# A change to a kernel

A Trainium2 kernel in raw Bass. Each change is traced through the code before it is run; then its result is given, and at the end why.

## The inputs

From the reference program:

~~~python
kernel_name = 'mk_prb_d1_jaxref_r8_3d8673'
~~~

The reference program's inputs, by name, type and shape:

~~~text
L0_attn_x: float32 [2, 1024, 256]
L0_attn_qkv_w: float32 [16, 48]
L0_attn_conv_w0: float32 [8, 1, 3, 3]
L0_attn_conv_b0: float32 [8]
L0_attn_conv_w1: float32 [8, 1, 3, 3]
L0_attn_conv_b1: float32 [8]
L0_attn_proj_w: float32 [16, 16]
L0_attn_proj_b: float32 [16]
L0_attn_ln_w: float32 [16]
L0_attn_ln_b: float32 [16]
L0_ffn_gate_weight: float32 [16, 256]
L0_ffn_e_score_correction_bias: float32 [16]
L0_ffn_gate_proj: float32 [16, 176, 256]
L0_ffn_up_proj: float32 [16, 176, 256]
L0_ffn_down_proj: float32 [16, 256, 176]
L0_ffn_shared_gate_w: float32 [352, 256]
L0_ffn_shared_up_w: float32 [352, 256]
L0_ffn_shared_down_w: float32 [256, 352]
~~~

## The kernel

This version passes the check below. Parts that the changes do not touch are left out, as marked.

~~~python
from contextlib import ExitStack
import concourse.bass as bass
from concourse import mybir
F32 = mybir.dt.float32
F32R = mybir.dt.float32r
I32 = mybir.dt.int32
ALU = mybir.AluOpType
ACT = mybir.ActivationFunctionType
AX = mybir.AxisListType
P = 128
B = 2
ROWS = 1024
H = 256
KT = H // P
T = B * ROWS
C = 16
TOK = H // C
WIN = 8
HD = C // 2
NE = 16
TOP = 6
I = 176
HALF = I // 2
SI = 2 * I
NBLK = 4
BT = T // NBLK
TILES = BT // P
SHARED = -(-SI // P)
UNITS = SHARED * NBLK
UP = 2 * KT * P
WTILE = UP + H
LN_EPS = 1e-5
COMBO = 3 * HD * P
NT = T * TOP // P + NE - 1
RT = NT + 1
KEEP = 8
REC = KT * 2 * I + 2 * H
XW = H + NE
RING = 7
LEAD = 4
LANES = 6
FLIGHT_AHEAD, FLIGHT = 2, 3
PACED = 40
YRING = 4
WINDOW_OPS = (41, 41, 41, 41)
AHEAD = 11
SENT_BY = 32
MARKS = (5, 9, 12, 14, 15, 16)
PARTS = 7
READY = {0: MARKS[0] * TOP, MARKS[0] * TOP - NE + 1: MARKS[1] * TOP, MARKS[1] * TOP - NE + 1: TOK * TOP}
DONE = {first: min(mark * TOP + NE - 1, NT) for first, mark in zip((0,) + MARKS[1:], MARKS[1:])}
C_QKV, C_PROJ, C_GATE = 0, 3 * C, 4 * C
C_ROW = C_GATE + KT * NE
R_BIAS, R_LNW, R_LNB, R_PB, R_CW, R_CB = 0, NE, NE + C, NE + 2 * C, NE + 3 * C, NE + 3 * C + 6 * HD
CONSTS = C_ROW + R_CB + 1
WARM_UP, KEEP_WARM = 22, 10
VISITS = C // 2
SHARED_NORMS = range(4, VISITS)
LTS = 4
ROWS_AT = 6
QKV_JOBS = B * WIN * 2
EARLY_JOBS = QKV_JOBS // 2
FIRST_JOBS = 6
LO_POOL = 2
SILS = 3
ROUTE_PLAN = {-1: 23, 0: 1, 1: 18, 2: 14, 3: 12, 4: 12}
HEADS_PLAN = {7: 1, 8: 2, 9: 2, 10: 1, 11: 1}
TAIL = NE - 2
XCHUNKS = ((0, 4), (4, 10), (10, 16))
OUT_CHUNKS = ((0, 4), (4, 8), (8, 12), (12, 15), (15, 16))
ATTX_AT = {40: ((0, 0),), 41: ((0, 1),), 42: ((0, 2),), 43: ((0, 3),), 44: ((1, 0),), 45: ((1, 1),), 46: ((1, 2),), 47: ((1, 3),),
           65: ((2, 0),), 66: ((2, 1),), 67: ((2, 2),), 68: ((2, 3),), 84: ((3, 0), (3, 1)), 85: ((3, 2), (3, 3))}
TRANSPOSES_AT = {50: (0,), 51: (1,), 52: (2,), 53: (3,), 54: (4,), 55: (5,), 56: (6,), 57: (7,),
                 87: (8, 9), 88: (10, 11), 89: (12, 13), 90: (14, 15)}
XN_AT = 87
XN_OUT_AT = 32
FULL = T * TOP // P
PADS_AT = 2
PROJECTIONS_AT = {91 + j: (j,) for j in range(8)}
PROJECTION_WEIGHTS_AT = range(85, 89)
NORM_AT = 100
GROUPS = ((0, 3), (3, 6), (6, 9), (9, 12), (12, 14), (14, 15), (15, 16))
WIDE = 3
FETCHES = tuple((first, last, k) for first, last in GROUPS for k in range(TOP))
FEW, PLACES = 4, 7
ADD_AT = {}
for _n in range(24):
    ADD_AT.setdefault(76 + 14 * _n // 9, []).append(_n)
def place_of(n):
    return n % FEW if n < 2 * FEW else n % PLACES
def before_at(n):
    return next((m for m in range(n - 1, -1, -1) if place_of(m) == place_of(n)), None)
def fetched(n):
    return sum(last - first for first, last, _ in (FETCHES[m] for m in range(n + 1) if place_of(m) == place_of(n)))
def quota_until(t):
    return min(sum(WINDOW_OPS) - AHEAD, 7 * min(t, SENT_BY) // 4 + (19 * max(t - SENT_BY, 0) + 9) // 10)
def attention_quota(t):
    return quota_until(t + 1) - quota_until(t)
def late_jobs(s):
    if s not in range(5):
        return (), (), ()
    n = FIRST_JOBS + 2 * s
    return (n,), (), (n + 1,)
def on_vector(n):
    return n >= EARLY_JOBS and n % 4 == 3
def job(n):
    if n < EARLY_JOBS:
        return 0, n // 2, n % 2
    return 1, n % WIN, (n - EARLY_JOBS) // WIN
class Tally:
    def __init__(self):
        self.n = 0
    def add(self, k=1):
        self.n += k
    def value(self):
        return self.n
def build(nc, x, wall, wexp, consts, out):
    ctx = ExitStack()
    with ctx:
        cursor = [16512]
        def at(name, shape, dt=F32, offset=None):
            size = 4
            for n in shape[1:]:
                size *= n
            if offset is None:
                offset = cursor[0]
                cursor[0] += -(-size // 32) * 32
            return nc.alloc_sbuf_tensor_at(name, shape, dt, offset=offset)
        def sem(name):
            return ctx.enter_context(nc.semaphore(name))
        xn_dram = nc.dram_tensor("xn_dram", [T, H], F32).ap()
        xs_dram = nc.dram_tensor("xs_dram", [(NT + 1) * P, XW], F32).ap()
        y_dram = nc.dram_tensor("y_dram", [NT * P, H], F32).ap()
        yacc = at("yacc", [P, TOK * H])
        prod_at = cursor[0]
        prod = at("prod", [P, 2, HD * P])
        upto_c = at("upto_c", [P, NE, TOK], F32R, prod_at + 1792 * 4)
        sc = at("sc", [P, HD * P])
        cst = at("cst", [P, CONSTS])
        ident = at("ident", [P, P])
# ... lines 141 to 144 left out
        expo = at("expo", [P, 8])
        idle = at("idle", [P, 1])
        gw = at("gw", [P, KT, 2 * NE], F32R)
        lane_f = at("lane_f", [P, 1])
        slot_i = at("slot_i", [P, KEEP * TOK], I32)
        w_row = at("w_row", [1, RT], I32)
        e_row = at("e_row", [1, RT], I32)
        pad_row = at("pad_row", [1, NE], I32)
        blk_at = cursor[0]
        blk_hi = at("blk_hi", [P, 3 * C * WIN], F32R)
        blk_lo = at("blk_lo", [P, 3 * C * WIN], F32R)
        spare = at("spare", [P, WIDE * H], F32, blk_at)
        assert cursor[0] == blk_at + 4 * WIDE * H
        q_at = cursor[0]
        qkv = at("qkv", [P, 2 * B * COMBO])
# ... lines 160 to 176 left out
        y_s = at("y_s", [P, YRING, H])
# ... lines 178 to 197 left out
        both = at("both", [2 * NE, NE])
        tri = at("tri", [P, P], F32R)
        all1 = at("all1", [P, P], F32R)
        selm = at("selm", [P, TOK * NE], F32R)
        ediag = at("ediag", [P, P], F32R)
        whole = at("whole", [P, (len(MARKS) + 1) * NE], I32)
        assert cursor[0] <= after_w, cursor[0] - after_w
        cursor[0] = after_w
        assert cursor[0] <= 229344, cursor[0]
        guA = [ctx.enter_context(nc.psum_tensor(f"gate{i}", [P, BT], F32)) for i in range(2)]
        guB = [ctx.enter_context(nc.psum_tensor(f"up{i}", [P, BT], F32)) for i in range(2)]
        ps_y = ctx.enter_context(nc.psum_tensor("ps_y", [P, TILES * H], F32))
        misc = [ctx.enter_context(nc.psum_tensor(f"misc{i}", [P, 512], F32)) for i in range(2)]
# ... lines 211 to 213 left out
        xn_in, out_sp, out_act, w_in, tail_in = sem("xn_in"), sem("out_sp"), sem("out_act"), sem("w_in"), sem("tail_in")
        raw_in = [sem(f"raw_in{i}") for i in range(SHARED)]
        sent = [sem(f"sent{i}") for i in range(LANES)]
        xg_in = [sem(f"xg_in{i}") for i in range(RING)]
        put = [sem(f"put{i}") for i in range(YRING)]
        got = [sem(f"got{i}") for i in range(PLACES)]
        added = sem("added")
        masks, zeros, gen, stat = sem("masks"), sem("zeros"), sem("gen"), sem("stat")
        rstd_ok, shift_ok, xn_ok, xn_odd = sem("rstd_ok"), sem("shift_ok"), sem("xn_ok"), sem("xn_odd")
        proj_ok, gw_ok, blk_ok, tp, hi_ok, lo_ok = sem("proj_ok"), sem("gw_ok"), sem("blk_ok"), sem("tp"), sem("hi_ok"), sem("lo_ok")
        lt_ps, lt_sb, both_ok, logit_ps, sig_ok = sem("lt_ps"), sem("lt_sb"), sem("both_ok"), sem("logit_ps"), sem("sig_ok")
        qkv_ps, qkv_ok, qkv_odd = sem("qkv_ps"), sem("qkv_ok"), sem("qkv_odd")
        tables, tri_ok, sel_ok, prefix_ps, ediag_ok, erow_ps, rows_ok = (
# ... lines 227 to 231 left out
        d_ok, y_ok = sem("d_ok"), sem("y_ok")
        first_ps, second_ps, xt_sb, gate_ok, mid_ok, it_sb, y_sb = (
            sem("first_ps"), sem("second_ps"), sem("xt_sb"), sem("gate_ok"), sem("mid_ok"), sem("it_sb"), sem("y_sb"))
# ... lines 235 to 243 left out
        Z = qkv[:, 4096:8192]
        xn2 = qkv[:, 8192:12288]
        SC, VAL, PAIR, GS, GR, BEAT, EIGHT, SUM, ONE, TWO = 0, 256, 512, 896, 960, 1024, 1280, 1408, 1536, 1792
        MORE, SAME, COUNT = 512, 768, 1024
        prodf = prod[:, :, :].rearrange("p a b -> p (a b)")
        def area(a, n):
            return prodf[:, a:a + n]
        def ce(a):
            return area(a, 256).rearrange("p (c e) -> p c e", e=NE)
        def lane_runs():
            return [(slice(32 * a + b, 32 * a + 32, 2), b, slice(a, 64, 4)) for a in range(4) for b in range(B)]
        def by_lane(table, b, r):
            return table[ROWS * b:ROWS * (b + 1), :].rearrange("(c r) w -> r c w", c=C)[r]
        places = [gat[:, i, :] for i in range(FEW - 1)] + [spare[:, :], sc[:, 0:WIDE * H]] + [prod[:, i, H:H + WIDE * H] for i in range(2)]
        def bank(n):
            return (misc[1][:, :], ps_y[:, 0:2 * H], ps_y[:, 2 * H:4 * H])[n % 3]
        def normed(engine, n):
            both = sum(m in SHARED_NORMS for m in range(n + 1))
            engine.wait_ge(xn_ok, 2 * (n + 1) - both)
            if n in SHARED_NORMS:
                engine.wait_ge(xn_odd, both)
        def lt_bank(n):
            return (guA[0], guA[1], guB[0], guB[1])[n % LTS][0:2 * NE, 0:2 * P]
        def job_bank(n):
            if FIRST_JOBS <= n < EARLY_JOBS:
                return misc[1][:, :]
            if n < FIRST_JOBS:
                return (misc[1][:, :], ps_y[:, 0:2 * H], ps_y[:, 2 * H:4 * H])[n % 3]
            return (misc[1][:, :], misc[0][:, :], ps_y[:, 0:2 * H], ps_y[:, 2 * H:4 * H])[n % 4]
        def qkv_home(bt, i, jh, br):
            c0 = (bt * 2 + br) * COMBO
            home = qkv[:, c0:c0 + COMBO].rearrange("p (t d k) -> p t d k", t=3, d=HD)
            if br == 0:
                return home[:, :, :, i * 16 + jh * 8:i * 16 + jh * 8 + 8]
            return home.rearrange("p t d (j i) -> p i t d j", i=WIN)[:, i, :, :, jh * 8:jh * 8 + 8]
        def rounds(t, later):
            return t + later + 3
        def landed(engine, lanes, n):
            for i, lane in enumerate(lanes):
                if len(range(i, n, LANES)):
                    engine.wait_ge(lane, 16 * len(range(i, n, LANES)))
        def zero_tiles(engine, t0, t1, done):
            engine.dma_start(xs_dram[t0 * P:t1 * P, :].rearrange("(t p) w -> p t w", p=P),
                             zrow[:, :].unsqueeze(1).to_broadcast([P, t1 - t0, XW])).then_inc(done, 16)
        def zero_pads(engine, queue, quads):
            engine.wait_ge(pads_ok, 1)
            engine.wait_ge(tail_zeros, 16)
            regs = [engine.alloc_register(f"pad_at{quads[0]}_{i}") for i in range(4)]
            for e in quads:
                queue.load(regs, pad_row[0:1, e:e + 4])
                for reg in regs:
                    row0 = queue.snap(reg, min_val=0, max_val=NT * P)
                    engine.dma_start(xs_dram[bass.ds(row0, P), :], zrow[:, :]).then_inc(pad_zeros, 16)
        def zeros_left(engine):
            engine.wait_ge(tail_zeros, 16)
            engine.wait_ge(pad_zeros, 16 * NE)
        def load_x(engine, n, b_of):
            c0, c1 = XCHUNKS[n]
            for run, b, r in lane_runs():
                if b == b_of:
                    engine.dma_start(yacc[run, c0 * H:c1 * H].rearrange("p (c w) -> p c w", w=H),
                                     x[b].rearrange("(c r) w -> r c w", c=C)[r, c0:c1, :]).then_inc(x_in[n], 16)
        def store_out(engine, i, b, done):
            c0, c1 = OUT_CHUNKS[i]
            engine.wait_ge(norm_ok, (c1 - 1) // TILES + 1)
            engine.wait_ge(added, TOP * sum(first < c1 for first, _ in GROUPS))
            for run, b_of, r in lane_runs():
                if b_of == b:
                    engine.dma_start(out[b].rearrange("(c r) w -> r c w", c=C)[r, c0:c1, :],
                                     yacc[run, c0 * H:c1 * H].rearrange("p (c w) -> p c w", w=H)).then_inc(done, 16)
        block = ctx.enter_context(nc.Block())
        @block.sync
        def _(sp):
            for n in range(len(XCHUNKS)):
                load_x(sp, n, 0)
                if n == 1:
                    sp.dma_start(cst[:, :], consts).then_inc(cst_in, 16)
            for m in range(SHARED):
                sp.dma_start(raw[:, m, :], wall[m]).then_inc(raw_in[m], 16)
            sp.wait_ge(zeros, 1)
            zero_tiles(sp, FULL, NT + 1, tail_zeros)
            for e in range(TAIL):
                sp.dma_start(wrec[:, e * REC:(e + 1) * REC], wexp[:, e * REC:(e + 1) * REC]).then_inc(w_in, 16)
            zero_pads(sp, nc.sync, range(0, NE // 2, 4))
            sp.wait_ge(d_ok, UNITS)
            sp.wait_ge(erow_ps, 1)
            sp.wait_ge(rows_ok, 2)
            sp.wait_ge(weights_ok, 1)
            sp.wait_ge(m_ok, UNITS)
            sp.dma_start(wrec[:, TAIL * REC:], wexp[:, TAIL * REC:]).then_inc(tail_in, 16)
            sp.wait_ge(qkv_ps, QKV_JOBS - WIN)
            def load_tile(t):
                if t in READY:
                    landed(sp, sent, READY[t])
                if t >= RING:
                    sp.wait_ge(mid_ok, t - RING + 1)
                sp.dma_start(xg[:, t % RING, :], xs_dram[t * P:(t + 1) * P, :]).then_inc(xg_in[t % RING], 16)
            def store_tile(t):
                sp.wait_ge(y_sb, t + 1)
                sp.dma_start(y_dram[t * P:(t + 1) * P, :], y_s[:, t % YRING, :]).then_inc(put[t % YRING], 16)
            for t in range(LEAD):
                load_tile(t)
            for t in range(NT + 3):
                if t + LEAD < NT:
                    load_tile(t + LEAD)
                if t >= 3:
                    store_tile(t - 3)
                if t - XN_OUT_AT in range(2 * 4):
                    run, b, r = lane_runs()[t - XN_OUT_AT]
                    sp.dma_start(by_lane(xn_dram, b, r), xw[run, :, 0:H]).then_inc(xn_out, 16)
                if XN_AT <= t < XN_AT + 2 * 4:
                    sp.wait_ge(attx_ok, 16)
                    sp.wait_ge(xn_out, 16 * 8)
                    run, b, r = lane_runs()[t - XN_AT]
                    sp.dma_start(xn2[run, :], xn_dram[ROWS * b:ROWS * (b + 1), :].rearrange("(k m) w -> k (m w)", m=TOK)[r]
                                 ).then_inc(xn_in, 16)
            for i in range(len(OUT_CHUNKS)):
                store_out(sp, i, 0, out_sp)
            sp.wait_ge(out_sp, 16 * 4 * len(OUT_CHUNKS))
            for i in range(YRING):
                sp.wait_ge(put[i], 16 * len(range(i, NT, YRING)))
        @block.gpsimd
        def _(pool):
            nc.gpsimd.memset(ident[:, :], 0.0).then_inc(gen, 1)
            nc.gpsimd.memset(mask8[:, :], 1.0).then_inc(gen, 1)
            nc.gpsimd.memset(expo[:, :], -0.5).then_inc(gen, 1)
            nc.gpsimd.memset(zrow[:, :], 0.0).then_inc(zeros, 1)
# ... lines 371 to 378 left out
            def power(q):
                c0, c1 = XCHUNKS[q]
                pool.wait_ge(stat, q + 1)
                nc.gpsimd.tensor_tensor(rstd[:, c0:c1], mv[:, c0:c1, 1], expo[:, 0:c1 - c0], ALU.pow).then_inc(rstd_ok, 1)
                pool.wait_ge(rstd_ok, q + 1)
                nc.gpsimd.tensor_tensor(mv[:, c0:c1, 0], mv[:, c0:c1, 0], rstd[:, c0:c1], ALU.mult).then_inc(shift_ok, 1)
            def split_lo(m):
                pool.wait_ge(wsplit_hi, m + 1)
                nc.gpsimd.tensor_tensor(w_lo[:, m, :], raw[:, m, :], w_hi[:, m, :].bitcast(F32), ALU.subtract
                                        ).then_inc(wsplit_lo, 1)
            def split_hi(m):
                pool.wait_ge(raw_in[m], 16)
                nc.gpsimd.tensor_copy(w_hi[:, m, :], raw[:, m, :]).then_inc(wsplit_hi, 1)
            def lo(u):
                pool.wait_ge(ihi_ok, u + 1)
                nc.gpsimd.tensor_tensor(in_lo[:, u % SILS, :], sil[:, u % SILS, :], in_hi[:, u % 2, :].bitcast(F32), ALU.subtract
                                        ).then_inc(ilo_ok, 1)
# ... lines 396 to 409 left out
            for u in range(LO_POOL):
                lo(u)
            pool.wait_ge(pad_zeros, 16 * NE)
            normed(pool, VISITS - 1)
            pool.wait_ge(weights_ok, 1)
            for n in range(TOK * TOP):
                c, k = divmod(n, TOP)
                if n % (4 * TOP) == 0:
                    pool.wait_ge(slots_ok, c // 4 + 1)
                landed_one = n - (FLIGHT_AHEAD if n < PACED else FLIGHT)
                if landed_one >= 0:
                    pool.wait_ge(sent[landed_one % LANES], 16 * (landed_one // LANES + 1))
                if (n - PACED) * 3 // 5 > 0:
                    pool.wait_ge(mid_ok, (n - PACED) * 3 // 5)
                o = c * KEEP + k
                nc.gpsimd.indirect_dma_start(xs_dram[0:DONE[max(d for d in DONE if d <= c)] * P, :],
                                             bass.IndirectOffsetOnAxis(slot_i[:, o:o + 1], 0), xw[:, c, :], None
                                             ).then_inc(sent[n % LANES], 16)
            def stored(c):
                for i in range(YRING):
                    pool.wait_ge(put[i], 16 * len(range(i, DONE[c], YRING)))
            for n, (first, last, k) in enumerate(FETCHES):
                if k == 0 and first in DONE:
                    stored(first)
                if before_at(n) is not None:
                    pool.wait_ge(added, before_at(n) + 1)
                elif n >= FEW:
                    pool.wait_ge(att_ok, 2 * B)
                for c in range(first, last):
                    o, there = c * KEEP + k, (c - first) * H
                    nc.gpsimd.indirect_dma_start(places[place_of(n)][:, there:there + H], None,
                                                 y_dram[0:DONE[max(d for d in DONE if d <= first)] * P, :],
                                                 bass.IndirectOffsetOnAxis(slot_i[:, o:o + 1], 0)).then_inc(got[place_of(n)], 16)
        @block.scalar
        def _(act):
            def split_hi(m):
                act.wait_ge(raw_in[m], 16)
                nc.scalar.activation(w_hi[:, m, :], raw[:, m, :], ACT.Copy).then_inc(wsplit_hi, 1)
            def norm(n):
                act.wait_ge(shift_ok, [q for q in range(len(XCHUNKS)) if XCHUNKS[q][0] <= 2 * n][-1] + 1)
                for c in (2 * n,) if n in SHARED_NORMS else (2 * n, 2 * n + 1):
                    nc.scalar.activation(xw[:, c, 0:H], yacc[:, c * H:(c + 1) * H], ACT.Identity, bias=mv[:, c, 0:1],
                                         scale=rstd[:, c:c + 1]).then_inc(xn_ok, 1)
            def high(n):
                act.wait_ge(tp, n + 1)
                nc.scalar.activation(xT_hi[:, :, 2 * n * P:(2 * n + 2) * P].rearrange("p k (c l) -> p c k l", c=2),
                                     bank(n).rearrange("p (c k l) -> p c k l", c=2, k=KT), ACT.Copy).then_inc(hi_ok, 1)
            def logits_out(n):
                act.wait_ge(lt_ps, n + 1)
                if n >= LTS:
                    act.wait_ge(logit_ps, n - LTS + 1)
                nc.scalar.activation(lt[:, n % LTS, :], lt_bank(n), ACT.Copy).then_inc(lt_sb, 1)
            def qkv_store(n):
                bt, i, jh = job(n)
                act.wait_ge(qkv_ps, n + 1)
                src = job_bank(n)[:, 0:3 * C * WIN].rearrange("p (t r d j) -> p r t d j", t=3, r=2, j=WIN)
                for br in range(2):
                    last = nc.scalar.activation(qkv_home(bt, i, jh, br), src[:, br], ACT.Copy)
                last.then_inc(qkv_ok, 1)
            def exponentials(b):
                act.wait_ge(sub_ok, b + 1)
                nc.scalar.activation(sc[:, :], sc[:, :], ACT.Exp, scale=HD ** -0.5).then_inc(exp_ok, 1)
            def silu(u):
                act.wait_ge(g_ps, u + 1)
                if u >= SILS:
                    act.wait_ge(d_ok, u - SILS + 1)
                nc.scalar.activation(sil[:, u % SILS, :], guA[u % 2][:, :], ACT.Silu).then_inc(sil_ok, 1)
            def hi(u):
                if u >= 2:
                    act.wait_ge(d_ok, u - 1)
                act.wait_ge(m_ok, u + 1)
                nc.scalar.activation(in_hi[:, u % 2, :], sil[:, u % SILS, :], ACT.Copy).then_inc(ihi_ok, 1)
# ... lines 482 to 520 left out
            def columns(t):
                if t - 3 in EXP_AT:
                    act.wait_ge(xt_sb, t)
                act.wait_ge(second_ps, rounds(t, -2))
                nc.scalar.activation(xgT[:, t % 2, :], guB[t % 2][:, 0:H], ACT.Copy).then_inc(xt_sb, 1)
            def gate(t):
                act.wait_ge(first_ps, t + 1)
                if t >= 2:
                    act.wait_ge(mid_ok, t - 1)
                nc.scalar.activation(gate_s[:, t % 2, :], guA[t % 2][:, 0:I], ACT.Silu).then_inc(gate_ok, 1)
            def middle(t):
                if t in EXP_AT:
                    act.wait_ge(it_sb, t)
                act.wait_ge(first_ps, t + 3)
                nc.scalar.activation(interT[:, t % 2, :], ps_y[0:HALF, t % 2 * 2 * H + H:(t % 2 + 1) * 2 * H], ACT.Copy).then_inc(it_sb, 1)
            def result(t):
                if t + 2 in EXP_AT and t:
                    act.wait_ge(y_sb, t)
                act.wait_ge(second_ps, rounds(t, 3))
                if t >= YRING:
                    act.wait_ge(put[t % YRING], 16 * (t // YRING))
                elif t == 0:
                    act.wait_ge(qkv_ps, QKV_JOBS)
                nc.scalar.activation(y_s[:, t % YRING, :], ps_y[:, t % 2 * 2 * H:t % 2 * 2 * H + H], ACT.Copy).then_inc(y_sb, 1)
# ... lines 545 to 595 left out
        def _(pe):
# ... lines 597 to 599 left out
            def transposes(n):
                if n >= 3:
                    pe.wait_ge(lo_ok, n - 2)
                normed(pe, n)
                for i in range(2):
                    for k in range(KT):
                        o = (i * KT + k) * P
                        last = nc.tensor.transpose(bank(n)[:, o:o + P], xw[:, 2 * n + i, k * P:(k + 1) * P], ident[:, :])
                last.then_inc(tp, 1)
# ... lines 609 to 627 left out
            def qkv_job(n):
                bt, i, jh = job(n)
                if n == 0:
                    pe.wait_ge(blk_ok, 1)
                    pe.wait_ge(lo_ok, VISITS)
                if n < FIRST_JOBS:
                    before = n - 3
                elif n < EARLY_JOBS:
                    before = n - 1 if n > FIRST_JOBS else FIRST_JOBS - 3
                else:
                    before = n - 4 if n >= EARLY_JOBS + 4 else EARLY_JOBS - 1
                if n == EARLY_JOBS + 1:
                    pe.wait_ge(rows_ok, 2)
                if n == EARLY_JOBS + 2:
                    pe.wait_ge(y_ok, NBLK)
                if before >= 0:
                    if on_vector(before):
                        pe.wait_ge(qkv_odd, (before - EARLY_JOBS) // 4 + 1)
                    else:
                        pe.wait_ge(qkv_ok, before + 1 - max(before + 1 - EARLY_JOBS, 0) // 4)
                for q, (xs, ws) in enumerate(((xT_hi, blk_hi), (xT_lo, blk_hi), (xT_hi, blk_lo))):
                    last = nc.tensor.matmul(job_bank(n)[:, 0:3 * C * WIN], xs[:, jh, 2 * i + bt:T:16], ws[:, :], start=(q == 0), stop=(q == 2))
                last.then_inc(qkv_ps, 1)
# ... lines 651 to 660 left out
                                            start=True, stop=True, skip_group_check=True)
                last.then_inc(prefix_ps, 1)
            def expert_rows():
                pe.wait_ge(ediag_ok, 1)
                nc.tensor.matmul(misc[0][:, 384:512], all1[:, :], ediag[:, :], start=True, stop=True,
                                 skip_group_check=True).then_inc(erow_ps, 1)
            def gate_up(u, between):
                tile, b = u % SHARED, u // SHARED
                if u >= 2:
                    pe.wait_ge(m_ok, u - 1)
                else:
                    pe.wait_ge(lt_sb, VISITS)
                pe.wait_ge(lo_ok, VISITS if b else 2)
                pe.wait_ge(wsplit_lo, tile + 1)
                for a, (ps, done) in enumerate(((guA[u % 2], g_ps), (guB[u % 2], u_ps))):
                    for k in range(KT):
                        w0 = (a * KT + k) * P
                        for q, (ws, xs) in enumerate(((w_hi, xT_hi), (w_hi, xT_lo), (w_lo, xT_hi))):
                            last = nc.tensor.matmul(ps[:, :], ws[:, tile, w0:w0 + P], xs[:, k, b * BT:(b + 1) * BT],
                                                    start=(k == 0 and q == 0), stop=(k == KT - 1 and q == 2))
                    last.then_inc(done, 1)
                    for n in late_jobs(between)[a]:
                        qkv_job(n)
            def down(u):
                tile, b = u % SHARED, u // SHARED
                first, final = tile == 0, tile == SHARED - 1
                if first and b:
                    pe.wait_ge(y_ok, b)
                if u == 0:
                    pe.wait_ge(lo_ok, VISITS)
# ... lines 691 to 722 left out
                    gate_up(s + 2, s)
                down(s)
                for n in late_jobs(s)[2]:
                    qkv_job(n)
                if s == ROWS_AT:
                    expert_rows()
            def columns(t):
                pe.wait_ge(xg_in[t % RING], 16 * (t // RING + 1))
                if t >= 2:
                    pe.wait_ge(xt_sb, t - 1)
                for k in range(KT):
                    last = nc.tensor.transpose(guB[t % 2][:, k * P:(k + 1) * P], xg[:, t % RING, k * P:(k + 1) * P], ident[:, :])
                return last
            def gate_up_tile(t, record):
                pe.wait_ge(xt_sb, t + 1)
                if t >= 2:
                    pe.wait_ge(mid_ok, t - 1)
                for k in range(KT):
                    last = nc.tensor.matmul(guA[t % 2][:, 0:2 * I], xgT[:, t % 2, k * P:(k + 1) * P],
                                            wrec[:, bass.ds(record + k * 2 * I, 2 * I)], start=(k == 0), stop=(k == KT - 1))
                return last
            def middle(t):
                pe.wait_ge(mid_ok, t + 1)
                if t >= 2:
                    pe.wait_ge(y_sb, t - 1)
                elif t == 0:
                    pe.wait_ge(qkv_ok, QKV_JOBS - EARLY_JOBS // 4)
# ... lines 750 to 754 left out
            def down_tile(t, record):
                pe.wait_ge(it_sb, t + 1)
                for k in range(2):
                    last = nc.tensor.matmul(ps_y[:, t % 2 * 2 * H:t % 2 * 2 * H + H], interT[:, t % 2, k * P:(k + 1) * P],
                                            wrec[0:HALF, bass.ds(record + KT * 2 * I + k * H, H)], start=(k == 0), stop=(k == 1))
                return last
# ... lines 761 to 813 left out
        def _(dve):
            mine = Tally()
            def do(ins):
                ins.then_inc(step, 1)
                mine.add()
            def settle(but=0):
                dve.wait_ge(step, mine.value() - but)
            def tt(o, a, b, op, but=0):
                settle(but)
                do(nc.vector.tensor_tensor(o, a, b, op))
# ... lines 824 to 834 left out
            def low(n):
                dve.wait_ge(hi_ok, n + 1)
                wide = slice(2 * n * P, (2 * n + 2) * P)
                nc.vector.tensor_tensor(xT_lo[:, :, wide].rearrange("p k (c l) -> p c k l", c=2),
                                        bank(n).rearrange("p (c k l) -> p c k l", c=2, k=KT),
                                        xT_hi[:, :, wide].bitcast(F32).rearrange("p k (c l) -> p c k l", c=2), ALU.subtract
                                        ).then_inc(lo_ok, 1)
            def norm(n):
                dve.wait_ge(shift_ok, [q for q in range(len(XCHUNKS)) if XCHUNKS[q][0] <= 2 * n][-1] + 1)
                c = 2 * n + 1
                nc.vector.tensor_scalar(xw[:, c, 0:H], yacc[:, c * H:(c + 1) * H], rstd[:, c:c + 1], mv[:, c, 0:1], ALU.mult, ALU.add
                                        ).then_inc(xn_odd, 1)
            def sum_of_both():
                dve.wait_ge(masks, 1)
                nc.vector.tensor_tensor(both[:, :], ident[0:2 * NE, 0:NE], ident[0:2 * NE, NE:2 * NE], ALU.add).then_inc(both_ok, 1)
            def gate_weights():
                dve.wait_ge(cst_in, 16)
                gate = cst[:, C_GATE:C_GATE + KT * NE].rearrange("p (k e) -> p k e", k=KT)
                do(nc.vector.tensor_copy(gw[:, :, 0:NE], gate))
                settle()
                nc.vector.tensor_tensor(gw[:, :, NE:2 * NE], gate, gw[:, :, 0:NE].bitcast(F32), ALU.subtract).then_inc(gw_ok, 1)
# ... lines 856 to 890 left out
            def dispatch_constants():
                dve.wait_ge(tables, 3)
                do(nc.vector.tensor_copy(all1[:, :], prod[:, 1, 0:P]))
                do(nc.vector.tensor_copy(begins[:, 0, 0:NE], zrow[:, 0:NE]))
                nc.vector.tensor_copy(tri[:, :], prod[:, 1, P:2 * P]).then_inc(tri_ok, 1)
# ... lines 896 to 910 left out
            def eights(values):
                settle()
                for c in range(TOK):
                    do(nc.vector.max(area(EIGHT + c * KEEP, KEEP), values[:, c, :]))
                    if c % 4 == 3:
                        yield
            def routing():
# ... lines 918 to 1018 left out
                def every(ap, n):
                    return ap[:, n * NE:(n + 1) * NE].unsqueeze(1).to_broadcast([P, TOK, NE])
# ... lines 1021 to 1051 left out
                    if c % 4 == 3:
                        some = slice((c - 3) * KEEP, (c + 1) * KEEP)
                        settle()
                        nc.vector.tensor_scalar(slot_i[:, some], area(EIGHT + some.start, 4 * KEEP), -1.0, None, ALU.add
                                                ).then_inc(slots_ok, 1)
                        yield
                one = work[:, 0:1]
                do(nc.vector.tensor_scalar(tiles[:, every_part], begin[:, every_part], lane_f[:, 0:1], None, ALU.is_le))
                settle()
                do(nc.vector.tensor_reduce(one, tiles[:, every_part], AX.X, ALU.add))
                settle()
                do(nc.vector.tensor_scalar(whole[:, 0:1], one, -1.0, None, ALU.add))
                settle()
# ... lines 1065 to 1067 left out
                settle()
                nc.vector.tensor_scalar(ediag[:, :], ident[:, :], one, None, ALU.mult).then_inc(ediag_ok, 1)
                yield
            def tile_experts():
                dve.wait_ge(weights_ok, 1)
                dve.wait_ge(erow_ps, 1)
                nc.vector.tensor_scalar(w_row[:, :], misc[0][0:1, 384:384 + RT], float(REC), None, ALU.mult).then_inc(rows_ok, 1)
                nc.vector.tensor_scalar(e_row[:, :], misc[0][0:1, 384:384 + RT], float(H), None, ALU.add).then_inc(rows_ok, 1)
            def mult(u):
                dve.wait_ge(u_ps, u + 1)
                dve.wait_ge(sil_ok, u + 1)
                nc.vector.tensor_tensor(sil[:, u % SILS, :], guB[u % 2][:, :], sil[:, u % SILS, :], ALU.mult).then_inc(m_ok, 1)
            def lo(u):
                dve.wait_ge(ihi_ok, u + 1)
                nc.vector.tensor_tensor(in_lo[:, u % SILS, :], sil[:, u % SILS, :], in_hi[:, u % 2, :].bitcast(F32), ALU.subtract
                                        ).then_inc(ilo_dve, 1)
            def y_sum(b):
                dve.wait_ge(d_ok, SHARED * (b + 1))
                for j in range(TILES):
                    c = TILES * b + j
                    acc = yacc[:, c * H:(c + 1) * H]
                    last = nc.vector.scalar_tensor_tensor(acc, ps_y[:, j * H:(j + 1) * H], row[:, R_LNB + c:R_LNB + c + 1], acc,
                                                          ALU.add, ALU.add)
                    if j + 1 < TILES:
                        do(last)
                last.then_inc(y_ok, 1)
            sum_of_both()
            norms(0)
# ... lines 1096 to 1106 left out
            def qkv_store(n):
                bt, i, jh = job(n)
                dve.wait_ge(qkv_ps, n + 1)
                src = job_bank(n)[:, 0:3 * C * WIN].rearrange("p (t r d j) -> p r t d j", t=3, r=2, j=WIN)
                for br in range(2):
                    last = nc.vector.tensor_copy(qkv_home(bt, i, jh, br), src[:, br])
                last.then_inc(qkv_odd, 1)
            def keys(ap, d):
                return ap.rearrange("p (d w k) -> p d k w", d=HD, k=WIN)[:, d]
# ... lines 1116 to 1125 left out
                    def score(d, but):
                        to = s if d == 0 else prod[:, d % 2, :]
                        qd = q.rearrange("p (d w q) -> p d w q", d=HD, q=WIN)[:, d]
                        tt(to.rearrange(kwq, k=WIN, q=WIN), qd.unsqueeze(1).to_broadcast([P, WIN, 16, WIN]),
                           keys(k, d).unsqueeze(3).to_broadcast([P, WIN, 16, WIN]), ALU.mult, but)
# ... lines 1131 to 1172 left out
                    def value(n, but):
                        pk = sk[:, n].rearrange("p (w q) -> p w q", q=WIN)
                        vk = vv.rearrange("p (d w k) -> p k d w", d=HD, k=WIN)[:, n]
                        tt(prod[:, n % 2, :].rearrange("p (d w q) -> p d w q", d=HD, q=WIN),
                           pk.unsqueeze(1).to_broadcast([P, HD, 16, WIN]), vk.unsqueeze(3).to_broadcast([P, HD, 16, WIN]),
                           ALU.mult, but)
# ... lines 1179 to 1192 left out
            def middle(t, weight):
                dve.wait_ge(gate_ok, t + 1)
                nc.vector.scalar_tensor_tensor(inter_s[:, t % 2, :], guA[t % 2][:, I:2 * I], xg[:, t % RING, bass.ds(weight, 1)],
                                               gate_s[:, t % 2, :], ALU.mult, ALU.mult).then_inc(mid_ok, 1)
            def tile_columns(t):
                dve.wait_ge(xt_sb, t)
                dve.wait_ge(second_ps, rounds(t, -2))
                nc.vector.tensor_copy(xgT[:, t % 2, :], guB[t % 2][:, 0:H]).then_inc(xt_sb, 1)
            def tile_middle(t):
                if t:
                    dve.wait_ge(it_sb, t)
                dve.wait_ge(first_ps, t + 3)
                nc.vector.tensor_copy(interT[:, t % 2, :], ps_y[0:HALF, t % 2 * 2 * H + H:(t % 2 + 1) * 2 * H]).then_inc(it_sb, 1)
            def tile_result(t):
                if t:
                    dve.wait_ge(y_sb, t)
                dve.wait_ge(second_ps, rounds(t, 3))
                if t >= YRING:
                    dve.wait_ge(put[t % YRING], 16 * (t // YRING))
                nc.vector.tensor_copy(y_s[:, t % YRING, :], ps_y[:, t % 2 * 2 * H:t % 2 * 2 * H + H]).then_inc(y_sb, 1)
# ... lines 1213 to 1215 left out
            def projected(j):
                dve.wait_ge(sq_ok, j + 1)
                nc.vector.tensor_tensor(Zt[:, 32 * j:32 * j + 32, :], misc[j % 2][:, :].rearrange("p (t c) -> p t c", c=C),
                                        row[:, R_LNW:R_LNW + C].unsqueeze(1).to_broadcast([P, 32, C]), ALU.mult).then_inc(z_sb, 1)
                do(nc.vector.tensor_reduce(var[:, 32 * j:32 * j + 32],
                                           xrow[:, j * 512:(j + 1) * 512].rearrange("p (t c) -> p t c", c=C), AX.X, ALU.add))
            def normalise():
# ... lines 1223 to 1238 left out
                for b in range(NBLK):
                    some = slice(TILES * b, TILES * b + TILES)
                    part = Zt[:, :, some]
                    acc = yacc[:, b * 1024:(b + 1) * 1024].rearrange("p (c t) -> p c t", c=TILES)
                    tt(part, part, dev.unsqueeze(2).to_broadcast([P, 2 * P, TILES]), ALU.mult)
                    yield
                    tt(part, part, xt[:, :, some], ALU.add)
                    yield
                    settle()
                    dve.wait_ge(added, sums.value())
                    nc.vector.tensor_tensor(acc, acc, part.rearrange("p t c -> p c t"), ALU.add).then_inc(norm_ok, 1)
                    parts.add()
                    yield
            sums, parts = Tally(), Tally()
            def add_results(n):
                first, last, _ = FETCHES[n]
                acc = yacc[:, first * H:last * H]
                dve.wait_ge(got[place_of(n)], 16 * fetched(n))
                if sums.value():
                    dve.wait_ge(added, sums.value())
                if parts.value():
                    dve.wait_ge(norm_ok, parts.value())
                nc.vector.tensor_tensor(acc, acc, places[place_of(n)][:, 0:(last - first) * H], ALU.add).then_inc(added, 1)
                sums.add()
            route = routing()
            heads = attention()
            for u in range(-1, UNITS):
# ... lines 1266 to 1272 left out
                    lo(u)
                if u >= SHARED + 1 and (u - 1) % SHARED == 0:
                    y_sum(u // SHARED - 1)
                if u == ROWS_AT + 2:
                    assert next(route, None) is None
                    tile_experts()
                for _ in range(HEADS_PLAN.get(u, 0)):
                    next(heads)
            y_sum(NBLK - 1)
            zeros_left(dve)
            for i in range(EARLY_JOBS // 4):
                qkv_store(EARLY_JOBS + 4 * i + 3)
                next(heads)
            assert AHEAD == sum(HEADS_PLAN.values()) + EARLY_JOBS // 4
            dve.wait_ge(qkv_ps, QKV_JOBS)
            late = normalise()
            weights = projection_weights()
            sets = [[dve.alloc_register(f"weight_of{s}_{i}") for i in range(4)] for s in range(2)]
            dve.wait_ge(rows_ok, 2)
            for t in range(NT):
                if t % 4 == 0:
# ... lines 1294 to 1303 left out
                for _ in range(attention_quota(t)):
                    next(heads)
                if t in PROJECTION_WEIGHTS_AT:
                    next(weights, None)
                for j in PROJECTIONS_AT.get(t - 1, ()):
                    projected(j)
                for n in ADD_AT.get(t, ()):
                    add_results(n)
                if t >= NORM_AT:
                    next(late)
            assert next(heads, None) is None
            for i, _ in enumerate(late):
                if i % 2:
                    add_results(sums.value())
            for n in range(sums.value(), len(FETCHES)):
                add_results(n)
EXP_AT = {next(t for t in range(1, NT) if quota_until(t - 1) >= sum(WINDOW_OPS[:b]) + 17 - AHEAD): b for b in range(2 * B)}
def kernel(**inputs):
    import numpy as np
    import concourse.bacc as bacc
    from concourse.bass_utils import run_bass_kernel_spmd as run
    a = {k: np.asarray(v) for k, v in inputs.items()}
    def tiles_up(w):
        w = np.concatenate([w, np.zeros((-len(w) % P, H), w.dtype)])
        return w.reshape(-1, P, KT, P).transpose(0, 3, 2, 1)
    def tiles_down(w):
        w = np.concatenate([w, np.zeros((-len(w) % P, H), w.dtype)])
        return w.reshape(-1, P, H)
    g = tiles_up(a["L0_ffn_shared_gate_w"])
    u = tiles_up(a["L0_ffn_shared_up_w"])
    d = tiles_down(a["L0_ffn_shared_down_w"].T)
    wall = np.ascontiguousarray(np.concatenate([g.reshape(SHARED, P, KT * P), u.reshape(SHARED, P, KT * P), d], axis=2))
    both = np.concatenate([a["L0_ffn_gate_proj"], a["L0_ffn_up_proj"]], axis=1)
    both = both.reshape(NE, 2 * I, KT, P).transpose(3, 0, 2, 1).reshape(P, NE, KT * 2 * I)
    low = a["L0_ffn_down_proj"].reshape(NE, H, 2, HALF).transpose(3, 0, 2, 1).reshape(HALF, NE, 2 * H)
    low = np.concatenate([low, np.zeros((P - HALF, NE, 2 * H), low.dtype)])
    wexp = np.ascontiguousarray(np.concatenate([both, low], axis=2).reshape(P, NE * REC))
    taps = np.stack([a["L0_attn_conv_w0"][:, 0, 1, :].T, a["L0_attn_conv_w1"][:, 0, :, 1].T])
    vec = np.concatenate([a["L0_ffn_e_score_correction_bias"], a["L0_attn_ln_w"], a["L0_attn_ln_b"], a["L0_attn_proj_b"],
                          taps.reshape(-1)])
    bias = np.tile(np.concatenate([a["L0_attn_conv_b0"], a["L0_attn_conv_b1"]]), WIN)[:, None]
    gate = a["L0_ffn_gate_weight"].T.reshape(KT, P, NE).transpose(1, 0, 2).reshape(P, KT * NE)
    consts = np.ascontiguousarray(np.concatenate(
        [np.tile(a["L0_attn_qkv_w"], (WIN, 1)), np.tile(a["L0_attn_proj_w"], (WIN, 1)), gate,
         np.broadcast_to(vec, (P, len(vec))), bias], axis=1))
    nc = bacc.Bacc("TRN2", target_bir_lowering=False, num_devices=1)
    arrays = {"x": np.ascontiguousarray(a["L0_attn_x"]), "wall": wall, "wexp": wexp, "consts": consts}
    args = [nc.dram_tensor(k, v.shape, mybir.dt.from_np(v.dtype), kind="ExternalInput").ap() for k, v in arrays.items()]
    o = nc.dram_tensor("out", (B, ROWS, H), F32, kind="ExternalOutput").ap()
    build(nc, *args, o)
    r = run(nc, [arrays], core_ids=[0])
    return r.results[0]["out"]
~~~

## The check

Each version is built for the chip and then run in the instruction-level simulator with its race detector on. The run must end, and the outputs must be finite and agree with the reference within bounds. A version can fail by a data race, a semaphore race, a deadlock, NaN or inf, wrong values, a read of memory that it has not written, or a refusal by the build. The simulator fills memory that was never written with NaN and refuses most reads of bytes that still belong to an earlier tile.

## Change 1, to the kernel above

~~~diff
--- before.py
+++ after.py
@@ -83,11 +83,11 @@
 WIDE = 3
 FETCHES = tuple((first, last, k) for first, last in GROUPS for k in range(TOP))
 FEW, PLACES = 4, 7
-ADD_AT = {}
-for _n in range(24):
-    ADD_AT.setdefault(76 + 14 * _n // 9, []).append(_n)
+COUNTED = 4
+OWN = COUNTED * TOP
+TOPS_AT, COUNTS_AT = 6, 9
 def place_of(n):
-    return n % FEW if n < 2 * FEW else n % PLACES
+    return n % FEW if n < OWN else n % PLACES
 def before_at(n):
     return next((m for m in range(n - 1, -1, -1) if place_of(m) == place_of(n)), None)
 def fetched(n):
@@ -150,6 +150,7 @@
         w_row = at("w_row", [1, RT], I32)
         e_row = at("e_row", [1, RT], I32)
         pad_row = at("pad_row", [1, NE], I32)
+        done_row = at("done_row", [1, COUNTED], I32)
         blk_at = cursor[0]
         blk_hi = at("blk_hi", [P, 3 * C * WIN], F32R)
         blk_lo = at("blk_lo", [P, 3 * C * WIN], F32R)
@@ -201,6 +202,10 @@
         selm = at("selm", [P, TOK * NE], F32R)
         ediag = at("ediag", [P, P], F32R)
         whole = at("whole", [P, (len(MARKS) + 1) * NE], I32)
+        tops = at("tops", [P, TOK])
+        top = at("top", [TOK, 1])
+        last_f = at("last_f", [1, TOK])
+        last_i = at("last_i", [1, COUNTED], I32)
         assert cursor[0] <= after_w, cursor[0] - after_w
         cursor[0] = after_w
         assert cursor[0] <= 229344, cursor[0]
@@ -217,7 +222,8 @@
         xg_in = [sem(f"xg_in{i}") for i in range(RING)]
         put = [sem(f"put{i}") for i in range(YRING)]
         got = [sem(f"got{i}") for i in range(PLACES)]
-        added = sem("added")
+        added, pool_added = sem("added"), sem("pool_added")
+        tops_ok, tops_ps, top_ok, last_ps, done_ok = sem("tops_ok"), sem("tops_ps"), sem("top_ok"), sem("last_ps"), sem("done_ok")
         masks, zeros, gen, stat = sem("masks"), sem("zeros"), sem("gen"), sem("stat")
         rstd_ok, shift_ok, xn_ok, xn_odd = sem("rstd_ok"), sem("shift_ok"), sem("xn_ok"), sem("xn_odd")
         proj_ok, gw_ok, blk_ok, tp, hi_ok, lo_ok = sem("proj_ok"), sem("gw_ok"), sem("blk_ok"), sem("tp"), sem("hi_ok"), sem("lo_ok")
@@ -306,7 +312,9 @@
         def store_out(engine, i, b, done):
             c0, c1 = OUT_CHUNKS[i]
             engine.wait_ge(norm_ok, (c1 - 1) // TILES + 1)
-            engine.wait_ge(added, TOP * sum(first < c1 for first, _ in GROUPS))
+            engine.wait_ge(pool_added, min(OWN, TOP * sum(first < c1 for first, _ in GROUPS)))
+            if TOP * sum(first < c1 for first, _ in GROUPS) > OWN:
+                engine.wait_ge(added, TOP * sum(first < c1 for first, _ in GROUPS) - OWN)
             for run, b_of, r in lane_runs():
                 if b_of == b:
                     engine.dma_start(out[b].rearrange("(c r) w -> r c w", c=C)[r, c0:c1, :],
@@ -329,6 +337,7 @@
             sp.wait_ge(erow_ps, 1)
             sp.wait_ge(rows_ok, 2)
             sp.wait_ge(weights_ok, 1)
+            sp.wait_ge(done_ok, 1)
             sp.wait_ge(m_ok, UNITS)
             sp.dma_start(wrec[:, TAIL * REC:], wexp[:, TAIL * REC:]).then_inc(tail_in, 16)
             sp.wait_ge(qkv_ps, QKV_JOBS - WIN)
@@ -428,11 +437,27 @@
             def stored(c):
                 for i in range(YRING):
                     pool.wait_ge(put[i], 16 * len(range(i, DONE[c], YRING)))
+            def own_sum(n):
+                first, last, _ = FETCHES[n]
+                acc = yacc[:, first * H:last * H]
+                pool.wait_ge(got[place_of(n)], 16 * fetched(n))
+                if n:
+                    pool.wait_ge(pool_added, n)
+                nc.gpsimd.tensor_tensor(acc, acc, places[place_of(n)][:, 0:(last - first) * H], ALU.add).then_inc(pool_added, 1)
+            counted = [pool.alloc_register(f"done{g}") for g in range(COUNTED)]
+            pool.wait_ge(y_ok, NBLK)
+            pool.wait_ge(done_ok, 1)
+            nc.gpsimd.load(counted, done_row[0:1, 0:COUNTED])
+            counted = [nc.gpsimd.snap(r, min_val=YRING + 1, max_val=NT) for r in counted]
             for n, (first, last, k) in enumerate(FETCHES):
-                if k == 0 and first in DONE:
+                if k == 0 and n < OWN:
+                    pool.wait_ge(y_sb, counted[n // TOP])
+                elif k == 0 and first in DONE:
                     stored(first)
-                if before_at(n) is not None:
-                    pool.wait_ge(added, before_at(n) + 1)
+                if before_at(n) is not None and before_at(n) < OWN:
+                    pool.wait_ge(pool_added, before_at(n) + 1)
+                elif before_at(n) is not None:
+                    pool.wait_ge(added, before_at(n) + 1 - OWN)
                 elif n >= FEW:
                     pool.wait_ge(att_ok, 2 * B)
                 for c in range(first, last):
@@ -440,6 +465,8 @@
                     nc.gpsimd.indirect_dma_start(places[place_of(n)][:, there:there + H], None,
                                                  y_dram[0:DONE[max(d for d in DONE if d <= first)] * P, :],
                                                  bass.IndirectOffsetOnAxis(slot_i[:, o:o + 1], 0)).then_inc(got[place_of(n)], 16)
+                if 1 <= n <= OWN:
+                    own_sum(n - 1)
         @block.scalar
         def _(act):
             def split_hi(m):
@@ -638,6 +665,7 @@
                     before = n - 4 if n >= EARLY_JOBS + 4 else EARLY_JOBS - 1
                 if n == EARLY_JOBS + 1:
                     pe.wait_ge(rows_ok, 2)
+                    pe.wait_ge(done_ok, 1)
                 if n == EARLY_JOBS + 2:
                     pe.wait_ge(y_ok, NBLK)
                 if before >= 0:
@@ -664,6 +692,13 @@
                 pe.wait_ge(ediag_ok, 1)
                 nc.tensor.matmul(misc[0][:, 384:512], all1[:, :], ediag[:, :], start=True, stop=True,
                                  skip_group_check=True).then_inc(erow_ps, 1)
+            def column_tops():
+                pe.wait_ge(tops_ok, 1)
+                nc.tensor.transpose(misc[0][0:TOK, 0:P], tops[:, :], ident[:, :]).then_inc(tops_ps, 1)
+            def tops_in_row():
+                pe.wait_ge(top_ok, 1)
+                nc.tensor.matmul(misc[0][0:1, P:P + TOK], top[:, :], ident[0:TOK, 0:TOK], start=True, stop=True,
+                                 skip_group_check=True).then_inc(last_ps, 1)
             def gate_up(u, between):
                 tile, b = u % SHARED, u // SHARED
                 if u >= 2:
@@ -726,6 +761,10 @@
                     qkv_job(n)
                 if s == ROWS_AT:
                     expert_rows()
+                if s == TOPS_AT:
+                    column_tops()
+                if s == COUNTS_AT:
+                    tops_in_row()
             def columns(t):
                 pe.wait_ge(xg_in[t % RING], 16 * (t // RING + 1))
                 if t >= 2:
@@ -1055,6 +1094,8 @@
                         nc.vector.tensor_scalar(slot_i[:, some], area(EIGHT + some.start, 4 * KEEP), -1.0, None, ALU.add
                                                 ).then_inc(slots_ok, 1)
                         yield
+                settle()
+                nc.vector.tensor_copy(tops[:, :], area(EIGHT, TOK * KEEP).rearrange("p (c k) -> p c k", k=KEEP)[:, :, 0]).then_inc(tops_ok, 1)
                 one = work[:, 0:1]
                 do(nc.vector.tensor_scalar(tiles[:, every_part], begin[:, every_part], lane_f[:, 0:1], None, ALU.is_le))
                 settle()
@@ -1073,6 +1114,19 @@
                 dve.wait_ge(erow_ps, 1)
                 nc.vector.tensor_scalar(w_row[:, :], misc[0][0:1, 384:384 + RT], float(REC), None, ALU.mult).then_inc(rows_ok, 1)
                 nc.vector.tensor_scalar(e_row[:, :], misc[0][0:1, 384:384 + RT], float(H), None, ALU.add).then_inc(rows_ok, 1)
+            def column_max():
+                dve.wait_ge(tops_ps, 1)
+                nc.vector.tensor_reduce(top[:, :], misc[0][0:TOK, 0:P], AX.X, ALU.max).then_inc(top_ok, 1)
+            def tiles_done():
+                dve.wait_ge(last_ps, 1)
+                groups = last_f[0:1, 0:COUNTED]
+                do(nc.vector.tensor_reduce(groups, misc[0][0:1, P:P + COUNTED * WIDE].rearrange("p (g c) -> p g c", c=WIDE), AX.X, ALU.max))
+                settle()
+                do(nc.vector.tensor_scalar(last_i[:, :], groups, P - 1.0, None, ALU.add))
+                settle()
+                do(nc.vector.tensor_scalar(last_i[:, :], last_i[:, :], 7, None, ALU.logical_shift_right))
+                settle()
+                nc.vector.tensor_scalar(done_row[:, :], last_i[:, :], float(YRING), None, ALU.add).then_inc(done_ok, 1)
             def mult(u):
                 dve.wait_ge(u_ps, u + 1)
                 dve.wait_ge(sil_ok, u + 1)
@@ -1245,6 +1299,7 @@
                     tt(part, part, xt[:, :, some], ALU.add)
                     yield
                     settle()
+                    dve.wait_ge(pool_added, min(OWN, TOP * sum(first < (b + 1) * TILES for first, _ in GROUPS)))
                     dve.wait_ge(added, sums.value())
                     nc.vector.tensor_tensor(acc, acc, part.rearrange("p t c -> p c t"), ALU.add).then_inc(norm_ok, 1)
                     parts.add()
@@ -1276,9 +1331,12 @@
                 if u == ROWS_AT + 2:
                     assert next(route, None) is None
                     tile_experts()
+                if u == TOPS_AT + 3:
+                    column_max()
                 for _ in range(HEADS_PLAN.get(u, 0)):
                     next(heads)
             y_sum(NBLK - 1)
+            tiles_done()
             zeros_left(dve)
             for i in range(EARLY_JOBS // 4):
                 qkv_store(EARLY_JOBS + 4 * i + 3)
@@ -1307,15 +1365,13 @@
                     next(weights, None)
                 for j in PROJECTIONS_AT.get(t - 1, ()):
                     projected(j)
-                for n in ADD_AT.get(t, ()):
-                    add_results(n)
                 if t >= NORM_AT:
                     next(late)
             assert next(heads, None) is None
             for i, _ in enumerate(late):
                 if i % 2:
-                    add_results(sums.value())
-            for n in range(sums.value(), len(FETCHES)):
+                    add_results(OWN + sums.value())
+            for n in range(OWN + sums.value(), len(FETCHES)):
                 add_results(n)
 EXP_AT = {next(t for t in range(1, NT) if quota_until(t - 1) >= sum(WINDOW_OPS[:b]) + 17 - AHEAD): b for b in range(2 * B)}
 def kernel(**inputs):
~~~

### Trace

1. The diff, hunk by hunk.
 - Constants: `ADD_AT` goes; `COUNTED = 4`, `OWN = 24`, `TOPS_AT, COUNTS_AT = 6, 9` arrive. `place_of` now uses `n % FEW` for n < 24, formerly n < 8.
 - SBUF: `done_row`, `tops`, `top`, `last_f`, `last_i`.
 - Semaphores: `pool_added`, `tops_ok`, `tops_ps`, `top_ok`, `last_ps`, `done_ok`.
 - `store_out`: splits its wait over `pool_added` and `added`.
 - Sync: waits for `done_ok` before the tail of `wrec`.
 - Pool: `own_sum`, four registers loaded from `done_row`, a `y_sb` wait on a register value, new place waits, `own_sum(n - 1)` after fetch n for 1 <= n <= 24.
 - TensorE: `column_tops` and `tops_in_row` write `misc[0]`; `qkv_job(17)` waits for `done_ok`.
 - VectorE: writes `tops`; `column_max`, `tiles_done`; `normalise` waits for `pool_added`; `add_results` starts at `OWN`.

2. Space. `tops` and `last_f` take 64 bytes each, `top` and `last_i` 32 each after rounding: 192 in the overlay, plus 32 for `done_row`. The left-out allocation lines prevent a total, and the growth is small.

3. Is the count right? `slot_i` is `area(EIGHT...)` minus 1, so that area holds slot + 1. `max` puts the largest at k = 0, and `tops` takes it. The transpose gives [16, 128], the reduce gives [16, 1], and the matmul with the identity gives one row of 16. `tiles_done` reads 12 of them as 4 groups of 3, which are the first four `GROUPS`. For a largest slot of 127: 128 + 127 = 255, shifted by 7 is 1 tile. For 128: 129 + 127 = 256, giving 2. Adding `YRING` gives 5 and 6. The formula is correct. The shift runs on int32, where the Trainium skill's page on DVE scalar operands says logical shifts are exact on raw bits. Each intermediate is preceded by `settle()`.

4. Does `y_sb >= done + 4` prove that `done` tiles are stored? It means results 0 to done + 3 are written. `result(t)` waits for `put[t % YRING]` at `16 * (t // YRING)`, so result done + 3 follows the store of tile done - 1, and the three before it cover the other ring slots. For done = 1, result 4 waits for `put[0] >= 16`. The order is transitive and closes.

5. Are the new small buffers written before their reads? `tops` is released by `tops_ok`, `top` by `top_ok`, and `done_row` by `done_ok` before Pool's load. Sync's `done_ok` wait protects the overlay from the tail load. `done_ok` comes after `y_sum(NBLK - 1)`, which needs `d_ok` at 12. Some of TensorE's main loop is left out, but `late_jobs` issues only jobs 6 to 15 there, so job 17 is not shown to precede the last `down`.

6. `misc[0]` is one bank. At s = 6 TensorE issues `expert_rows()`, then `column_tops()`. `tile_experts` on VectorE reads `misc[0][0:1, 384:...]` after `erow_ps`. Is the transpose into `misc[0][0:16, 0:128]` ordered with those reads? It waits only for `tops_ok`, which VectorE raised before `ediag_ok`. Nothing makes it wait for `rows_ok`. The columns are disjoint, but bank and quadrant are shared, and the Trainium skill's PSUM page says that a TensorE write against a VectorE read of one bank and quadrant collides. VectorE may already be waiting at `erow_ps` when `expert_rows` completes. This is a possible bank conflict that depends on timing and on what the detector counts; it stays open.

7. `tops_in_row` waits for `top_ok`; `column_max` runs at u = 9, behind `tile_experts` at u = 8, so this write follows both reads. `tiles_done` reads after `last_ps`, and job 17 overwrites after `done_ok`. These close.

8. Pool's sums and `yacc`. `y_ok >= NBLK` stands before them, so the shared sums have finished. Each `own_sum(n)` waits for `got[...]` and for `pool_added >= n`. `normalise` waits for the sums of its block: for b = 0, groups starting below 4 are two, so 12; for b = 3, the cap is 24. `acc`, the operands and `places` 0 to 3 are SBUF, legal for GpSimd.

9. Place 3 is `spare`, over `blk_hi` and `blk_lo`. Its first fetch, n = 3, comes after the register wait on `y_sb`; ACT's `result(0)` waits for `qkv_ps` at `QKV_JOBS` if ACT takes tile 0. Which engine takes it lies in left-out lines, so no finding rests on it.

10. Can every place wait be met in Pool's own order?
 - n = 0 to 3: `before_at` is None. After fetch 1 comes `own_sum(0)`, after fetch 3 `own_sum(2)`.
 - n = 4: place 0, `before_at` 0, wait `pool_added >= 1`. Sums 0, 1, 2 were issued earlier, so 3 is reachable.
 - n = 12: `before_at` 8, wait for 9. Sums 0 to 10 are issued, 11 reachable.
 - n = 23: place 3, `before_at` 19, wait for 20. Sums 0 to 21 give 22. Afterwards `own_sum(22)` brings 23.
 - n = 24: the rule changes. `24 < OWN` is false, so the place is 24 % 7 = 3. Fetch 23 used 23 % 4 = 3. Hence `before_at(24) = 23`, which is below `OWN`, and the line is `pool.wait_ge(pool_added, 24)`.

11. Who brings `pool_added` to 24? Its only printed increment is in `own_sum`, and the 24th is `own_sum(23)`. The line `if 1 <= n <= OWN: own_sum(n - 1)` stands after the fetch in the loop body, so `own_sum(23)` belongs to trip n = 24, behind the wait for 24. Before that wait Pool has issued `own_sum(0)` to `own_sum(22)`: 23 increments. Is there an earlier call or another engine? No printed VectorE line raises `pool_added`; it only waits on it. Waits on Pool's stream block what follows, so the semaphore stays at 23. No timing changes this.

12. The others stall behind it: `add_results(24)` waits for `got[3]` from fetch 24, later blocks of `normalise` wait for `pool_added` 24, and `store_out` for chunks reaching column 9 or beyond needs 24 too.

13. Ranking. The deadlock in step 11 is certain on every schedule. The bank overlap in step 6 sits earlier in the program but is only possible. The forecast is that Pool stops for ever at fetch 24, waiting for its own later sum.

Verdict before the run: it deadlocks (chance of passing: 2 in 100).

### Result

The version failed with a data race.

~~~text
PsumBankConflict: PSUM bank conflict (core 0): DVE READ(misc0) and the earlier PE WRITE(misc0) both use PSUM bank 6, partitions 0-31, and nothing orders them: the earlier instruction is PE instruction #362 and engine DVE is only synchronized with PE instructions through #361.
Prior Instruction I-3650 :  PE Matmult wait:S[tops_ok]>=1 out=[dt.float32@misc0_set:[[512, 16], [1, 128]]] in=[dt.float32@ident_54_set:[[128, 128], [1, 128]], dt.float32@tops_101_set:[[16, 128], [1, 16]]] start_tensor_calc=True stop_tensor_calc=True is_transpose=True tile_size=(128, 32) tile_position=(0, 0)  update:S[tops_ps]++1
Current Instruction I-8608 : DVE TensorScalarPtr wait:S[erow_ps]>=1 out=[dt.int32@w_row_64_set:[[112, 1], [1, 112]]] in=[dt.float32@misc0_set+384:[[512, 1], [1, 112]], 1216] op0=AluOpType.mult reverse0=False op1=AluOpType.bypass reverse1=False apply_transpose=False is_tensor_scalar_addr=False is_scalar_tensor_tensor=False is_tensor_tensor_scan=False negate_second_output=False  update:S[rows_ok]++1
~~~

## Trying a fix

Step 6 found this: I-3650 is `column_tops`, PE #362, and I-8608 is the `w_row` read, whose `erow_ps` covers PE only through #361. Issuing the transpose before `expert_rows` makes `erow_ps` cover both. Step 11's deadlock needs `own_sum(23)` before fetch 24's wait.

~~~diff
--- before.py
+++ after.py
@@ -466,6 +466,8 @@
                                                  y_dram[0:DONE[max(d for d in DONE if d <= first)] * P, :],
                                                  bass.IndirectOffsetOnAxis(slot_i[:, o:o + 1], 0)).then_inc(got[place_of(n)], 16)
-                if 1 <= n <= OWN:
+                if 1 <= n < OWN:
                     own_sum(n - 1)
+                if n == OWN - 1:
+                    own_sum(n)
         @block.scalar
         def _(act):
@@ -695,4 +697,5 @@
             def column_tops():
                 pe.wait_ge(tops_ok, 1)
+                pe.wait_ge(ediag_ok, 1)
                 nc.tensor.transpose(misc[0][0:TOK, 0:P], tops[:, :], ident[:, :]).then_inc(tops_ps, 1)
             def tops_in_row():
@@ -760,8 +763,8 @@
                 for n in late_jobs(s)[2]:
                     qkv_job(n)
+                if s == TOPS_AT:
+                    column_tops()
                 if s == ROWS_AT:
                     expert_rows()
-                if s == TOPS_AT:
-                    column_tops()
                 if s == COUNTS_AT:
                     tops_in_row()
~~~

TensorE writes complete in order, so `erow_ps` now orders both writes before VectorE's reads. The `ediag_ok` wait keeps the transpose as late as before. `own_sum(23)` now follows fetch 23, so `pool_added` reaches 24 before fetch 24 waits. No space, semaphore or count changes. The remaining risk is the register wait on `y_sb` and the count arithmetic, which the failed run may not have reached, and left-out uses of `misc[0]`. Chance of passing: 80 in 100.

The patched version ran through, but was refused by a rule of the check.

~~~text
loaded_wait: it waits on a semaphore against a value that is loaded from memory and that nothing bounds; a chip waits for ever on a negative one: load it with value_load(min_val=, max_val=), which asserts them, or wait against max(value, 0): ['Pool_Pool_done0_snap_1224', 'Pool_Pool_done1_snap_1226', 'Pool_Pool_done2_snap_1228', 'Pool_Pool_done3_snap_1230']
~~~

### A second try, on top of the first

The run shows that the first try closed its faults: the version ran through, with neither the bank conflict nor the deadlock, and a rule that the first failure hid now refuses it. The message names four snapped registers, `done0` to `done3`. The change fills them with `nc.gpsimd.load` from `done_row`, snaps them, and uses them in `pool.wait_ge(y_sb, counted[n // TOP])`. The refusal shows that the rule does not count the bounds given to `snap` as an assertion on the loaded value. The counts are at least 1 tile plus `YRING`, so 5 is a true lower bound, and column 9's `DONE` of 87 puts the top at 91, below `NT` = 111. A repair has to assert those bounds at the load. `value_load` is the form that the message names. The other printed snap from memory, in `zero_pads`, feeds an address and no wait.

~~~diff
--- before.py
+++ after.py
@@ -445,9 +445,7 @@
                     pool.wait_ge(pool_added, n)
                 nc.gpsimd.tensor_tensor(acc, acc, places[place_of(n)][:, 0:(last - first) * H], ALU.add).then_inc(pool_added, 1)
-            counted = [pool.alloc_register(f"done{g}") for g in range(COUNTED)]
             pool.wait_ge(y_ok, NBLK)
             pool.wait_ge(done_ok, 1)
-            nc.gpsimd.load(counted, done_row[0:1, 0:COUNTED])
-            counted = [nc.gpsimd.snap(r, min_val=YRING + 1, max_val=NT) for r in counted]
+            counted = [nc.gpsimd.value_load(done_row[0:1, g:g + 1], min_val=YRING + 1, max_val=NT) for g in range(COUNTED)]
             for n, (first, last, k) in enumerate(FETCHES):
                 if k == 0 and n < OWN:
~~~

Each of the four words of `done_row` is now loaded with asserted bounds from 5 to 111, so the wait on `y_sb` can never see a negative count. The loads stay behind `done_ok`, and the order of waits, sums and fetches is unchanged from a version that ran through. The risk is in the call itself: its form for one element, and the registers that four loads and their assertions take. Chance of passing: 85 in 100.

The patched version passed the check.

The run confirms the three parts together: the transpose ahead of `expert_rows`, `own_sum(23)` before fetch 24, and the asserted loads; no run took one alone, and the patched version was not run on a chip. The patch cures the race and the deadlock. By the code's arithmetic the counts were in bounds already; the last hunk asserts it, which meets the check's rule and changes no count that is waited for. Given up: one load for four words. No overlap of the last sum with fetch 24 is lost, since fetch 24 reuses place 3 and has to wait for `own_sum(23)` in any case. The second try's sentence "A repair has to assert those bounds at the load" is too strict: the message also allows a wait against `max(value, 0)`. For the race, `tile_experts` could instead wait for `tops_ps` (not run).

## Why change 1 failed

The rule comes from the message, and the Trainium skill's PSUM page says the same: two engines may not use one PSUM bank and quadrant unless something orders them. Before the change, the next printed writer of `misc[0]`, job 17, stood behind `pe.wait_ge(rows_ok, 2)`, which covered both reads, `w_row` and `e_row`.

The refusal of the first try has its own rule: a wait on a count loaded from memory needs bounds asserted at the load, or has to be against `max(value, 0)`, since a chip waits for ever on a negative one.

A chip can be harmed by the bank overlap too (not run). That page measures a TensorE write against a VectorE read at disjoint columns as an error with mostly wrong read data when they overlap in time, and in the failing version nothing keeps them apart.

The trace in hindsight. Step 6 found the exact pair, but left it open as "a possible bank conflict that depends on timing and on what the detector counts". Step 13 then ranked it below the deadlock because it "is only possible". That assumed the checker needs a bad schedule, whereas a missing order holds on every schedule. The conflict also lies at s = 6, long before Pool's fetch 24, so it is met first.

Steps 10 and 11 recount correctly. That deadlock was not run, since the race stopped the version earlier. The patched version does not have it: `if n == OWN - 1:` calls `own_sum(n)` in trip 23.

Step 4 proved what the wait on `y_sb` means, but no step asked whether its loaded count was bounded by an assertion. The first try's run refused that.

To carry over. When a change adds an access to a PSUM bank and quadrant that another engine also reads or writes, look for an order between the two, even at disjoint columns. Count a missing order as a failure on every schedule, and rank it by where it stands in the program. Where a wait takes its count from memory, look for asserted bounds at the load or for a wait against `max(value, 0)`.
